# A change to a kernel

A Trainium2 kernel in raw Bass. Each change is traced through the code before it is run; then its result is given, and at the end why.

## The inputs

From the reference program:

~~~python
kernel_name = 'mk_gnn_ffn_d1_gnn_r8_1947c7'
~~~

The reference program's inputs, by name, type and shape:

~~~text
x: float32 [2500, 512]
src: int32 [40000]
dst: int32 [40000]
L0_gnn_W_e: float32 [8, 512, 64]
L0_gnn_W_r: float32 [8, 512, 64]
L0_gnn_a: float32 [8, 320]
L0_ffn_Wg: float32 [512, 8]
L0_ffn_W1: float32 [8, 512, 256]
L0_ffn_b1: float32 [8, 256]
L0_ffn_W2: float32 [8, 256, 512]
L0_ffn_b2: float32 [8, 512]
~~~

## The kernel

This version passes the check below. Parts that the changes do not touch are left out, as marked.

~~~python
from contextlib import ExitStack
import concourse.bass as bass
from concourse import mybir
F32 = mybir.dt.float32
BF16 = mybir.dt.bfloat16
I32 = mybir.dt.int32
U32 = mybir.dt.uint32
U16 = mybir.dt.uint16
ALU = mybir.AluOpType
ACT = mybir.ActivationFunctionType
AX_X = mybir.AxisListType.X
P = 128
N = 2500
F = 512
NB = -(-N // P)
TAIL = N - (NB - 1) * P
HEADS = 8
D = F // HEADS
CH = F // P
E = 40000
EROWS = 80
EC = E // EROWS
Q = 336
GT = 4
G = Q // GT
STRIPS = 14
TG = G // STRIPS
SQ = Q // STRIPS
L = SQ * P
LC = GT * P
TW = F + HEADS
RADIX = 4096
PAD = RADIX - 1
TOP = (NB * P - 1) * RADIX + PAD
SLOPE = 0.2
EPS = 1e-5
BIG = 1.0e30
EXPERTS = 8
HID = 256
HCH = HID // P
NT = (2 * N + EXPERTS * (P - 1)) // P
STAT_LAG = 4
STAT_PARTS = (slice(0, 4), slice(4, 12), slice(12, NB))
RING, FLAT, LRING, SOON = 5, 3, 4, 1
ORDER = [(tg, st) for tg in range(TG) for st in range(STRIPS)]
KEY_TURNS = ((16, "r", 0), (16, "e", 2), (18, "r", 0), (18, "e", 3))
assert EROWS * EC == E and Q * P >= E + (NB - 1) * (P - 1) and STRIPS * TG == G and EROWS <= 96 and EC <= F
AHEAD = 6
HOME = GT * TW + F
WIDE_AT = (GT - 1) * TW
ROWS_ROOM = 2 * CH * LC * 2 + (RING - FLAT) * HOME
# ... lines 52 to 57 stand in the diff
    ap = ap.unsqueeze(axis)
    shape = list(ap.shape)
    shape[axis] = n
    return ap.to_broadcast(shape)
class Space:
    def __init__(self, nc, ctx):
        self.nc, self.ctx = nc, ctx
    def sb(self, name, shape, dt=F32):
        return self.ctx.enter_context(self.nc.sbuf_tensor(name, shape, dt))
    def ps(self, name, shape, dt=F32):
        return self.ctx.enter_context(self.nc.psum_tensor(name, shape, dt))
class Chain:
    def __init__(self, sem):
        self.sem, self.count = sem, 0
    def on(self, eng):
        def link(ins):
            self.mark(ins)
            eng.wait_ge(self.sem, self.count)
        return link
    def mark(self, ins):
        self.count += 1
        ins.then_inc(self.sem, 1)
def settle_roots(dve, link, mv, var, root, rstd, shift):
    link(dve.reciprocal(rstd, root))
    link(dve.tensor_tensor(rstd, rstd, var, ALU.mult))
    link(dve.tensor_tensor(root, rstd, root, ALU.add))
    link(dve.tensor_scalar(root, root, 0.5, None, ALU.mult))
    link(dve.reciprocal(rstd, root))
    return dve.scalar_tensor_tensor(shift, mv, -1.0, rstd, ALU.mult, ALU.mult)
def project_and_sort(nc, k, sem, x, src, dst, we, wr, a, table_d, both_d, he_d, local_d):
    x_sb, hrs = k["x_sb"], k["hrs"]
    XB, SB, XT, AR = 6, 6, 4, 4
    with ExitStack() as ctx:
        s = Space(nc, ctx)
        part_of = lambda n: k["rows"][:, n * CH * F:(n + 1) * CH * F]
        w_e = part_of(0).rearrange("p (c f) -> p c f", c=CH)
        w_r = part_of(1).rearrange("p (c f) -> p c f", c=CH)
        a_all = s.sb("a_all", [P, HEADS, 4 * D])
        prod = part_of(2).rearrange("p (c h d) -> p c h d", c=CH, h=HEADS)
        lin = s.sb("lin", [P, CH, 2 * HEADS])
        dif = s.sb("dif", [P, CH, HEADS])
        st = s.sb("st", [P, NB, 6])
        mv = s.sb("mv", [P, NB, 2])
# ... lines 101 to 130 left out
        turn_in = s.sb("key_turn_in", [P, F])
# ... lines 132 to 144 left out
        lines_made, ident_made, number_made, window_made, made = sem("lines_made"), sem("ident_made"), sem("number_made"), sem("window_made"), sem("constants_made")
# ... lines 146 to 152 left out
        loaded, tail_clear = sem("edges_loaded"), sem("tail_clear")
# ... lines 154 to 157 left out
        def on_sync(sp):
            sp.dma_start(src_i[:, :], src.rearrange("(p t) -> p t", t=EC)).then_inc(loaded, 16)
            sp.dma_start(dst_i[:, :], dst.rearrange("(p t) -> p t", t=EC)).then_inc(loaded, 16)
# ... lines 161 to 181 left out
            for b in range(NB):
                sp.wait_ge(he_ready, b + 1)
                sp.dma_start(he_d[b * P:(b + 1) * P, :], he[:, b % 2, :]).then_inc(he_out[b % 2], 16)
# ... lines 185 to 191 left out
            for n in range(LRING):
                tg, st = ORDER[n]
                sp.dma_start(k["spread"][:, n, :], local_d[st * TG + tg, :].partition_broadcast(P)).then_inc(k["locals_in"][n], 16)
        def on_gpsimd(pool):
            link = Chain(made).on(pool)
# ... lines 197 to 223 left out
            for t in range(TG + 1):
                link(pool.affine_select(out=k["pick"][:, t, :, 0:STRIPS, :], in_=k["pick"][:, t, :, 0:STRIPS, :],
                                        compare_op=ALU.not_equal, fill=1.0, base=-t,
                                        pattern=[[0, CH], [-TG, STRIPS], [0, 2]], channel_multiplier=1))
# ... lines 228 to 239 left out
            for n in range(SOON):
                tg, st = ORDER[n]
                q = (st * TG + tg) * GT
                for t in range(GT):
                    wide = t == GT - 1
                    pool.indirect_dma_start(k["gd"][:, n, t * TW:HOME if wide else (t + 1) * TW], None, both_d if wide else table_d,
                                            bass.IndirectOffsetOnAxis(ap=k["target"][:, q + t:q + t + 1], axis=0)).then_inc(k["rows_in"][n], 16)
        def on_scalar(act):
# ... lines 248 to 251 left out
            def tally(t):
                if t == 0:
                    act.wait_ge(loaded, 32)
# ... lines 255 to 260 left out
            def normalise(b):
                act.wait_ge(normed, 1 + sum(b >= cols.start for cols in STAT_PARTS[1:]))
# ... lines 263 to 325 left out
        def on_tensor(pe):
# ... lines 327 to 379 left out
            def key_point(b, product, c):
                if (b, product, c) in KEY_TURNS:
                    turn_key(KEY_TURNS.index((b, product, c)))
# ... lines 383 to 403 left out
        def on_vector(dve):
            link = k["dve_chain"].on(dve)
            mark = k["dve_chain"].mark
            at = [0]
            def prepare(n, first):
                cols = STAT_PARTS[n]
                if first:
                    for b in range(cols.start, cols.stop):
                        if b % 4 == 0:
                            dve.wait_ge(xin[b // 4], 16 if b < 16 else 32)
                        dve.bn_stats(st[:, b, :], x_sb[:, b, :]).then_inc(stats, 1)
                    dve.wait_ge(stats, 2 * cols.start + len(range(cols.start, cols.stop)))
                    for b in range(cols.start, cols.stop):
                        dve.bn_aggr(mv[:, b, :], st[:, b, :]).then_inc(stats, 1)
# ... lines 418 to 446 left out
            def exchange(h, mirror=False, out=None):
                had = key[at[0]]
                if out is None:
                    at[0] = 1 - at[0]
                    out = key[at[0]]
# ... lines 452 to 463 left out
            def turn_squares():
                had = key[at[0]]
                at[0] = 1 - at[0]
                link(dve.transpose(key[at[0]][:, :], had[:, :]))
            def sign_for(m, out=None):
                had = key[at[0]]
                if out is None:
                    at[0] = 1 - at[0]
                    out = key[at[0]]
# ... lines 473 to 479 left out
            def come_back(n):
                dve.nop().then_inc(key_out, 1)
                dve.wait_ge(key_turned, n + 1)
                link(dve.tensor_copy(key[at[0]][:, :], k_ps[:, :]))
# ... lines 484 to 502 left out
            def insert_pads():
# ... lines 504 to 510 left out
                now = key[at[0]][pads, :]
# ... lines 512 to 516 left out
            dve.wait_ge(loaded, 32)
# ... lines 518 to 565 left out
            link(dve.scalar_tensor_tensor(k["target"][:, :], pad_b, float(-PAD), part_b, ALU.mult, ALU.add))
# ... lines 567 to 569 left out
            link(dve.tensor_scalar(is_pad, part, float(PAD), None, ALU.is_equal))
            link(dve.tensor_scalar(part, whole, 12, P - 1, ALU.logical_shift_right, ALU.bitwise_and))
            dve.wait_ge(xn_ready, NB)
            link(dve.scalar_tensor_tensor(k["local_rows"][:, :], is_pad, float(P), part, ALU.mult, ALU.add))
            dve.nop().then_inc(extracted, 1)
            link(dve.tensor_scalar(part, whole, 12, None, ALU.logical_shift_right))
            link(dve.scalar_tensor_tensor(segment[:, :], part, 2.0, is_pad, ALU.mult, ALU.add))
            dve.nop().then_inc(key_out, 1)
            mark(dve.tensor_tensor(k["runs"][:, 1:F], segment[:, 1:F], segment[:, 0:F - 1], ALU.is_equal))
            split_lins()
            link(dve.tensor_scalar(k["tile_block_i"][:, :], whole_b, 19, None, ALU.logical_shift_right))
            link(dve.tensor_scalar(part_b, whole_b, 12, P - 1, ALU.logical_shift_right, ALU.bitwise_and))
            link(dve.scalar_tensor_tensor(k["local"][:, :], pad_b, float(P), part_b, ALU.mult, ALU.add))
            dve.wait_ge(key_turned, 6)
            link(dve.tensor_tensor(k["runs"][:, 0:1], segment[:, 0:1], k_ps[:, 0:1], ALU.is_equal))
            link(dve.memset(k["runs"][0:1, 0:1], 0.0))
            dve.wait_ge(k["dve_chain"].sem, k["dve_chain"].count)
            dve.nop().then_inc(extracted, 1)
        return dict(sync=on_sync, gpsimd=on_gpsimd, scalar=on_scalar, tensor=on_tensor, vector=on_vector)
def score_edges(nc, k, sem, a, table_d, both_d, local_d, he_d, early_d):
    PICK_AT, LEAD_AT = 2, 2 + TG + 1
    hrs, lins, att = k["hrs"], k["lins"], k["att"]
    raw, heads, cin = k["raw_a"], k["heads"], k["cin"]
    with ExitStack() as ctx:
        s = Space(nc, ctx)
        half = 2 * CH * LC
        ab, uv = (k["rows"][:, n * half:(n + 1) * half].rearrange("p (r c j) -> p r c j", r=2, c=CH) for n in range(2))
        gd_more = k["rows"][:, 2 * half:].rearrange("p (r w) -> p r w", w=HOME)
        home_of = lambda n: k["gd"][:, n % RING, :] if n % RING < FLAT else gd_more[:, n % RING - FLAT, :]
        rows_of = lambda n: home_of(n)[:, 0:GT * TW].rearrange("p (t w) -> p t w", w=TW)
        spread = k["spread"]
        hot = s.sb("hot_t", [P, 2, LC], BF16)
        home = k["x_sb"][:, :, :].rearrange("p b f -> p (b f)")[:, FLAT * HOME:]
        first = home[:, 0:LC]
        lin_sum = s.sb("lin_sum", [P, GT, HEADS])
        extra = s.sb("extra", [P, 2, GT, CH, 16, 2])
        spare = extra[0:1, :, :, :, :, :].rearrange("p r t c s h -> p (r t c s h)")
        hm = spare[:, 0:4 * P].rearrange("p (n c h s) -> p n c h s", n=4, c=CH, h=2)
        run = spare[:, 4 * P:6 * P].rearrange("p (n c h s) -> p n c h s", n=2, c=CH, h=2)
        al = s.sb("al", [P, L])
        pen = s.sb("pen", [P, L + 1], BF16)
        lead = s.sb("lead", [P, L], BF16)
        fw = s.sb("fw", [P, L])
# ... lines 613 to 618 stand in the diff
        lin_ps = s.ps("lin_ps", [P, 2, F])
        lin_row = lin_ps[:, 0, :]
        picked = sem("runs_picked")
        got, locs = k["rows_in"], k["locals_in"]
        lin_summed = sem("lin_summed")
        hots, gathered, dready, dturned = sem("hot_ready"), sem("src_rows"), sem("diff_ready"), sem("diff_turned")
# ... lines 625 to 630 stand in the diff
        order = ORDER
        use = lambda n, t: GT * n + t + min(max(n - PICK_AT + 1, 0), TG + 1)
        def on_sync(sp):
            def keep_early(n):
                tg, st = order[n]
# ... lines 636 to 641 stand in the diff
                sp.dma_start(spread[:, n % LRING, :], local_d[st * TG + tg, :].partition_broadcast(P)).then_inc(locs[n % LRING], 16)
                keep_early(n - LRING)
            for n in range(G - LRING, G):
                keep_early(n)
            sp.wait_ge(dturned, CH * G)
            sp.wait_ge(extras, G)
# ... lines 648 to 656 stand in the diff
                r = n % RING
                if n >= RING:
                    pool.wait_ge(dturned, CH * (n - RING) + CH)
                    pool.wait_ge(extras, n - RING + 1)
                    pool.wait_ge(early_out[r], 16 * (n // RING))
                q = (st * TG + tg) * GT
                for t in range(GT):
# ... lines 664 to 669 stand in the diff
            pool.wait_ge(extras, G)
# ... lines 671 to 677 stand in the diff
            link = k["dve_chain"].on(dve)
            mark = k["dve_chain"].mark
            def one_hot(n):
                dve.wait_ge(locs[n % LRING], 16 * (n // LRING + 1))
                dve.tensor_scalar(hot[:, n % 2, :], spread[:, n % LRING, :], k["line"][:, :], None, ALU.is_equal).then_inc(hots, 1)
            def subtract(n, t):
                if t == 0:
                    dve.wait_ge(got[n % RING], 16 * GT * (n // RING + 1))
                dve.wait_ge(gathered, GT * n + t + 1)
                row = rows_of(n)[:, t, 0:F]
                dve.tensor_tensor(row, row, gs_ps[:, use(n, t) % 3, :], ALU.subtract).then_inc(dready, 1)
            def times(n, c):
                dve.wait_ge(ur, CH * n + c + 1)
                dve.tensor_tensor(uv[:, n % 2, c, :], uv[:, n % 2, c, :], ab[:, n % 2, c, :], ALU.mult).then_inc(vr, 1)
            def sum_lin(n):
                dve.tensor_reduce(lin_sum[:, :, :], lin_ps[:, n % 2, 0:GT * 3 * HEADS].rearrange("p (t i h) -> p t h i", t=GT, i=3),
                                  AX_X, ALU.add).then_inc(lin_summed, 1)
            def add_lin(n):
                tg, st = order[n]
                if tg >= 2 and st == 0:
                    dve.wait_ge(red, STRIPS * (tg - 1))
                dve.wait_ge(lin_summed, n + 1)
                dve.tensor_tensor(extra[:, tg % 2, :, :, st, :], lin_sum[:, :, :].rearrange("p t (c h) -> p t c h", c=CH),
                                  rows_of(n)[:, :, F:TW].rearrange("p t (c h) -> p t c h", c=CH), ALU.add).then_inc(extras, 1)
            def penalties(t):
                n = t + PICK_AT
                width = LC if t < TG else 1
                dve.wait_ge(picked, t + 1)
                dve.tensor_scalar(pen[:, t * LC:t * LC + width], gs_ps[:, (use(n, 0) - 1) % 3, 0:width], -1.0, BIG,
                                  ALU.add, ALU.mult).then_inc(dready, 1)
            def lead_penalties(tg):
                lo, hi = tg * LC, (tg + 1) * LC
                if tg == 0:
                    dve.wait_ge(dready, use(TG + PICK_AT, 0))
                    mark(dve.memset(lead[:, 0:1], 0.0))
                    link(dve.tensor_tensor_scan(lead[:, 1:hi], pen[:, 1:hi], pen[:, 1:hi], 0.0, ALU.min, ALU.min))
                else:
                    link(dve.tensor_tensor_scan(lead[:, lo:hi], pen[:, lo:hi], pen[:, lo:hi], lead[:, lo - 1:lo], ALU.min, ALU.min))
                if tg == TG - 1:
                    mark(dve.tensor_tensor(ends[:, 0:1], lead[:, L - 1:L], pen[:, 0:1], ALU.add))
                    link(dve.tensor_tensor(ends[:, 2:3], lead[:, L - 1:L], pen[:, L:L + 1], ALU.add))
            def strip_scores(tg, step):
                lo, hi = tg * LC, (tg + 1) * LC
# ... lines 721 to 733 left out
            for n in range(G + 2):
                if 0 <= n - PICK_AT <= TG:
# ... lines 736 to 757 left out
                if 0 <= n - LEAD_AT < TG:
# ... lines 759 to 767 left out
            dve.tensor_reduce(k["through"][:, :], k["not_before"][:, :], AX_X, ALU.add).then_inc(k["ends_counted"], 1)
            for step in range(4):
                strip_scores(TG - 1, step)
            dve.wait_ge(k["dve_chain"].sem, k["dve_chain"].count)
# ... lines 772 to 787 left out
            for tg in range(TG - 1, -1, -1):
                lo, hi = tg * LC, (tg + 1) * LC
                link(dve.scalar_tensor_tensor(fw[:, lo:hi], lead[:, lo:hi], carry[:, 0:1], fw[:, lo:hi], ALU.add, ALU.max))
                after = carry[:, 1:2] if tg == TG - 1 else fw[:, hi:hi + 1]
# ... lines 792 to 794 left out
        def on_tensor(pe):
            pe.wait_ge(k["extracted"], 3)
            def pick(t):
# ... lines 798 to 800 left out
                width = LC if t < TG else 1
                pe.matmul(gs_ps[:, i % 3, 0:width], k["pick"][:, t, :, :, :].rearrange("p c s h -> p (c s h)"),
                          k["runs"][:, 0:width], start=True, stop=True).then_inc(picked, 1)
            def blocks_of(n):
                tg, st = order[n]
                q = (st * TG + tg) * GT
# ... lines 807 to 810 left out
            def fetch(n, t, blk):
                pe.wait_ge(hots, n + 1)
# ... lines 813 to 815 left out
                for piece in range(3):
                    pe.matmul(gs_ps[:, use(n, t) % 3, :], h, hrs[:, bass.ds(blk, 1), piece, :].rearrange("p a f -> p (a f)"),
# ... lines 818 to 820 left out
                pe.matmul(lin_ps[:, n % 2, t * 3 * HEADS:(t + 1) * 3 * HEADS], h,
                          lins[:, bass.ds(blk, 1), :, :].rearrange("p a i f -> p (a i f)"),
# ... lines 823 to 831 left out
            def reduce(n):
                tg, st = order[n]
                if st == 0 and tg >= 1:
                    pe.wait_ge(kept, tg)
                column = slice(30 - 2 * st, 62 - 2 * st)
                final = st == STRIPS - 1
# ... lines 838 to 843 left out
                for c in range(CH):
                    if n == G - 1 or c == 0:
                        pe.wait_ge(vr, CH * n + (c + 1 if n == G - 1 else CH))
                    last = pe.matmul(sc_ps[32 * c:32 * (c + 1), :], heads[:, column], uv[:, n % 2, c, :],
                                     start=(st == 0), stop=final, tile_position=(0, 32 * c), skip_group_check=True)
                last.then_inc(red, 1)
            for n in range(G + 2):
                if n < G:
                    blocks = blocks_of(n)
                if 0 <= n - PICK_AT <= TG:
# ... lines 854 to 869 left out
            for n in range(TG):
                tg = TG - 1 - n
# ... lines 872 to 878 left out
        def on_scalar(act):
# ... lines 880 to 898 left out
            for n in range(TG):
                tg = TG - 1 - n
# ... lines 901 to 906 left out
            act.wait_ge(att_turned, TG)
            act.copy(att[:, 0:GT, :, :, :].rearrange("p t c s h -> p (t c s h)"), d_ps[:, (TG - 1) % 2, :]).then_inc(att_kept, 1)
        return dict(sync=on_sync, gpsimd=on_gpsimd, scalar=on_scalar, tensor=on_tensor, vector=on_vector)
def sum_messages(nc, k, sem, x, he_d, early_d, wg, w1, w2):
    RING, ROWS = 4, AHEAD
    GB = 4
    x_sb, acc, att = k["x_sb"], k["acc"], k["att"]
    accs = acc.rearrange("p (b h w) -> p b h w", h=HEADS, w=HW)
    st = k["st"]
    with ExitStack() as ctx:
        s = Space(nc, ctx)
        g = k["msg_rows"].rearrange("p r (t c h d) -> p r t c h d", t=GT, c=CH, h=2)
        msg = s.sb("msg", [P, RING, GT * HEADS * HW])
        msgs = msg[:, :, :].rearrange("p r (t c h w) -> p r t c h w", t=GT, c=CH, h=2)
        halves = msg[:, :, :].rearrange("p r (t j w) -> p r t j w", t=GT, j=2)
        hot = s.sb("hot", [P, RING, GT, P])
        small = s.sb("small", [P, NB * HEADS + CH * 32 + 32 + P])
        rden = small[:, 0:NB * HEADS].rearrange("p (b h) -> p b h", h=HEADS)
        mv = s.sb("mv2", [P, NB, 2])
        var = s.sb("var2", [P, NB])
        root = s.sb("root2", [P, NB])
        through_i = s.sb("tiles_through_i", [1, P], I32)
        wg_sb = small[:, NB * HEADS:NB * HEADS + CH * 32].rearrange("p (c e) -> p c e", c=CH)
        sum_parts = small[:, NB * HEADS + CH * 32:NB * HEADS + CH * 32 + 32]
        averages = small[:, NB * HEADS + CH * 32 + 32:]
        lt = hot[:, 0:2, :, :].rearrange("p r t n -> p r (t n)")
        xt = msg[:, 0:2, 0:CH * GB * P].rearrange("p r (c n) -> p r c n", c=CH)
        m_ps = s.ps("m_ps", [P, SLOTS, 2, F])
        t_ps = s.ps("t_ps2", [P, 2, F])
        g_ps = s.ps("g_ps", [P, NB + 1, EXPERTS])
        l_ps = m_ps[:, 0, :, :]
        half_of = lambda ap: ap.rearrange("p (j h) w -> p j (h w)", j=2)
        hots, summed = sem("m_weights_then_hots"), sem("m_tiles_summed_and_one")
        made = sem("m_made")
        got = k["msg_rows_in"]
        xback, clear = sem("x_back"), sem("x_tail_clear")
        freed, evacuated, ends, opened = sem("slot_free"), sem("block_out"), sem("ends_turned_then_ready"), sem("tile_may_be_summed")
        turns, slots, through, none, ends_counted = k["turns"], k["slots"], k["through"], k["none"], k["ends_counted"]
        att_turned, att_kept = k["att_turned"], k["att_kept"]
        rden_ready, scaled, xadd, stats = sem("rden_ready"), sem("acc_scaled"), sem("x_added"), sem("stats2")
        rready, rdone, wgin, gate_made = sem("var_ready2"), sem("root_done2"), sem("wg_in"), sem("gate_constants")
        tp, xt_ready, gated = sem("x_turned2"), sem("xt_ready2"), sem("gated")
        scaled_act, wg_mean, wg_centred = sem("acc_scaled_by_act"), sem("wg_mean"), sem("wg_centred")
        SCALED_BY_ACT = (2, 4, 7, 9, 12, 14)
# ... lines 951 to 958 stand in the diff
        def on_sync(sp):
            def open_group(n):
                q = first_tile(n)
                _, turn = nc.values_load_multi_w_load_instructions(
                    turns[0:1, q:q + GT], engines=[mybir.EngineType.SP], min_val=1, max_val=NB,
                    skip_runtime_bounds_check_because="NB less a tile's block, which is below NB, in 16 bits")
                sp.wait_ge(hots, 2 * (n + 1))
                for t in range(GT - 1, -1, -1):
                    sp.wait_ge(made, GT * n + GT - t)
                    sp.wait_ge(freed, turn[t])
                    sp.nop().then_inc(opened, 1)
            sp.wait_ge(ends_counted, 1)
            for done in range(G):
                open_group(done)
                n = done + ROWS
                if n >= G:
# ... lines 975 to 980 stand in the diff
                        sp.wait_ge(clear, 1)
                    rows = P if b < NB - 1 else TAIL
                    sp.dma_start(x_sb[0:rows, b, :], x[b * P:b * P + rows, :]).then_inc(xback, 16)
                if b == NB and rest == 0:
                    sp.wait_ge(gate_made, 1)
                    sp.dma_start(wg_sb[:, :, 0:EXPERTS], wg.rearrange("(c p) e -> p c e", p=P)).then_inc(wgin, 16)
            sp.wait_ge(made, GT * G)
            win = k["weights_in"]
            for e in range(EXPERTS):
                sp.dma_start(k["w1_sb"][:, e, :, :], w1[e, :, :].rearrange("(c p) h -> p c h", p=P)).then_inc(win, 16)
                sp.dma_start(k["w2_sb"][:, e, :, :], w2[e, :, :].rearrange("(c p) f -> p c f", p=P)).then_inc(win, 16)
        def on_gpsimd(pool):
            pool.wait_ge(att_turned, TG)
            pool.memset(wg_sb[:, :, :], 0.0).then_inc(gate_made, 1)
            pool.memset(sum_parts[:, :], 0.0).then_inc(gate_made, 1)
            pool.memset(averages[:, :], 1.0 / F).then_inc(gate_made, 1)
            pool.wait_ge(gate_made, 3)
            for c in range(CH):
                pool.affine_select(out=sum_parts[:, :], in_=sum_parts[:, :], compare_op=ALU.not_equal, fill=1.0,
                                   base=-32 * c, pattern=[[-1, 32]], channel_multiplier=1).then_inc(gate_made, 1)
# ... lines 1001 to 1007 stand in the diff
            pool.wait_ge(rden_ready, 1)
            for b in range(NB):
                if b in SCALED_BY_ACT:
                    continue
                if b >= FIRST:
                    pool.wait_ge(rden_ready, 2)
                row = accs[:, b, :, 0:D]
                pool.tensor_tensor(row, row, bcast(rden[:, b, :], 2, D), ALU.mult).then_inc(scaled, 1)
        def on_scalar(act):
            act.wait_ge(ends, 2)
            for o in range(NB):
                end = act.value_load(through_i[0:1, o:o + 1], min_val=1, max_val=Q + 1)
                act.wait_ge(summed, end)
                sums = m_ps[:, slot_of(o), :, 0:HEADS // 2 * HW]
                act.copy(half_of(accs[:, o, :, :]), sums).then_inc(evacuated, 1)
                if o + SLOTS < NB:
                    act.wait_ge(evacuated, o + 1)
                    act.copy(sums, none[:, :].unsqueeze(2).to_broadcast([P, 2, HEADS // 2 * HW])).then_inc(freed, 1)
            def turned(b):
                act.wait_ge(tp, b + 1)
                group, t = b // GB, b % GB
                if group >= 2 and t == 0:
                    act.wait_ge(logit, group - 1)
                act.copy(xt[:, group % 2, :, t * P:(t + 1) * P],
                         t_ps[:, b % 2, :].rearrange("p (c n) -> p c n", c=CH)).then_inc(xt_ready, 1)
            def keep(group):
                act.wait_ge(logit, group + 1)
                if group >= 2:
                    act.wait_ge(gated, group - 1)
                act.copy(lt[:, group % 2, :], l_ps[:, group % 2, :]).then_inc(kept, 1)
            act.wait_ge(rden_ready, 1)
            for b in SCALED_BY_ACT:
                for h in range(HEADS):
                    last = act.activation(accs[:, b, h, 0:D], accs[:, b, h, 0:D], ACT.Copy, scale=rden[:, b, h:h + 1])
                last.then_inc(scaled_act, 1)
            act.activation(root[:, 0:1], k["line"][:, :], ACT.Sqrt)
            for b in range(NB):
                turned(b)
                if b % GB == 1 and b > GB:
                    keep(b // GB - 1)
            keep(NB // GB - 1)
            act.wait_ge(rready, 1)
            act.activation(root[:, :], var[:, :], ACT.Sqrt).then_inc(rdone, 1)
        def on_vector(dve):
            link = k["dve_chain"].on(dve)
            mark = k["dve_chain"].mark
            dve.wait_ge(att_turned, TG)
            dve.wait_ge(att_kept, TG - 1)
            for o in range(SLOTS):
                dve.memset(m_ps[:, slot_of(o), :, 0:HEADS // 2 * HW], 0.0).then_inc(freed, 1)
            def weigh(n, t):
                r, tg, strip = n % RING, (G - 1 - n) % TG, (G - 1 - n) // TG
                weight = att[:, tg * GT + t, :, strip, :]
                if 0 < GT * n + GT - 1 - t < GT * (AHEAD + 2):
                    dve.wait_ge(made, GT * n + GT - 1 - t)
                dve.tensor_tensor(msgs[:, r, t, :, :, 0:D], g[:, n % ROWS, t, :, :, :], bcast(weight, 3, D),
                                  ALU.mult).then_inc(made, 1)
            for n in range(G):
                r, tg, strip = n % RING, (G - 1 - n) % TG, (G - 1 - n) // TG
# ... lines 1067 to 1069 left out
                if n < TG:
                    dve.wait_ge(att_kept, n + 1)
                dve.tensor_tensor(hot[:, r, :, :], bcast(k["iota"][:, :], 1, GT), bcast(k["local"][:, q:q + GT], 2, P),
                                  ALU.is_equal).then_inc(hots, 1)
                dve.tensor_copy(msgs[:, r, :, :, :, D], att[:, tg * GT:(tg + 1) * GT, :, strip, :]).then_inc(hots, 1)
                dve.wait_ge(got[n % ROWS], rows_landed(n))
                dve.wait_ge(loaded[n % ROWS], row_loaded(n))
# ... lines 1077 to 1095 left out
            for b in range(NB + STAT_LAG):
# ... lines 1097 to 1100 left out
                if b < NB:
                    if b in SCALED_BY_ACT:
                        dve.wait_ge(scaled_act, SCALED_BY_ACT.index(b) + 1)
                    else:
                        dve.wait_ge(scaled, b + 1 - sum(c < b for c in SCALED_BY_ACT))
                    row = x_sb[:, block_at(b), :].rearrange("p (h d) -> p h d", h=HEADS)
                    dve.tensor_tensor(row, row, accs[:, b, :, 0:D], ALU.add).then_inc(xadd, 1)
                if b >= STAT_LAG:
                    c = b - STAT_LAG
                    dve.wait_ge(xadd, c + 1)
                    dve.bn_stats(st[:, c, :], x_sb[:, block_at(c), :]).then_inc(stats, 1)
            dve.wait_ge(stats, NB)
            for c in range(NB):
                dve.bn_aggr(mv[:, c, :], st[:, c, :]).then_inc(stats, 1)
# ... lines 1115 to 1120 left out
        def on_tensor(pe):
# ... lines 1122 to 1124 left out
            for n in range(G):
# ... lines 1126 to 1129 left out
                for t in range(GT - 1, -1, -1):
                    pe.wait_ge(opened, GT * n + GT - t)
                    for j in range(2):
                        last = pe.matmul(m_ps[:, bass.ds(slot[t], 1), j, 0:HEADS // 2 * HW].rearrange("p a f -> p (a f)"),
                                         hot[:, r, t, :], halves[:, r, t, j, :], start=False, stop=True, skip_group_check=True)
                    last.then_inc(summed, 1)
            def logits(group):
                pe.wait_ge(xt_ready, (group + 1) * GB)
                if group == 0:
                    pe.wait_ge(wg_centred, 1)
                if group >= 2:
                    pe.wait_ge(kept, group - 1)
                for c in range(CH):
                    last = pe.matmul(l_ps[32 * c:32 * (c + 1), group % 2, :], wg_sb[:, c, :], xt[:, group % 2, c, :],
                                     start=True, stop=True, tile_position=(0, 32 * c), skip_group_check=True)
                last.then_inc(logit, 1)
            def turn_back(group):
                pe.wait_ge(kept, group + 1)
                for t in range(GB):
                    last = pe.matmul(g_ps[:, block_at(group * GB + t), :], lt[:, group % 2, t * P:(t + 1) * P], sum_parts[:, 0:EXPERTS],
# ... lines 1150 to 1170 left out
def route(nc, k, sem, xn_d, b1, b2):
    with ExitStack() as ctx:
# ... lines 1173 to 1199 left out
        order = s.sb("order_of", [P, 2 * NB, 2], BF16)
# ... lines 1201 to 1208 left out
        second = s.sb("second", [P, NT])
# ... lines 1210 to 1218 left out
        with nc.Block() as block:
# ... lines 1220 to 1232 left out
            def _(pool):
# ... lines 1234 to 1239 left out
                pool.tensor_copy(order[:, :, :], bcast(order_i[:, :], 2, 2)).then_inc(ids, 1)
# ... lines 1241 to 1269 left out
            def _(dve):
# ... lines 1271 to 1314 left out
                link(dve.tensor_tensor(parts[:, 0, :, :, :], in_tile[:, :, :, :], bcast(order[:, :, :], 2, NT2 // 2), ALU.mult))
# ... lines 1316 to 1335 left out
                link(dve.tensor_scalar(second[:, :], taken[:, 0, :], float(NB) + 0.5, float(-NB * P), ALU.is_ge, ALU.mult))
                link(dve.scalar_tensor_tensor(whose[:, :], taken[:, 0, :], float(P), taken[:, 1, :], ALU.mult, ALU.add))
                link(dve.tensor_scalar(whose[:, :], whose[:, :], float(-P), None, ALU.add))
                link(dve.tensor_tensor(second[:, :], whose[:, :], second[:, :], ALU.add))
                link(dve.tensor_scalar(k["slots"][:, :, 0], second[:, :], 0.0, None, ALU.max))
                link(dve.scalar_tensor_tensor(empty[:, :], taken[:, 0, :], 0.5, empty[:, :], ALU.is_lt, ALU.mult))
                dve.tensor_tensor(k["slots"][:, :, 1], whose[:, :], empty[:, :], ALU.add)
def experts(nc, k, sem, xn_d, pairs_d):
    R = 4
    w1, w2, b1, b2 = k["w1_sb"], k["w2_sb"], k["b1_sb"], k["b2_sb"]
    with ExitStack() as ctx:
# ... lines 1347 to 1367 left out
        def expert_of(n, engine):
            _, (e,) = nc.values_load_multi_w_load_instructions(
                k["tile_expert"][0:1, bass.ds(n, 1)], engines=[engine], min_val=0, max_val=EXPERTS - 1,
# ... lines 1371 to 1381 left out
        def on_gpsimd(pool):
            def gather(n, r):
                if isinstance(n, int) and n < R:
                    where = k["slots"].bitcast(U32)[:, n, 0:1]
                else:
                    pool.tensor_copy(token[:, r:r + 1], k["slots"][:, bass.ds(n, 1), 0]).then_inc(gix, 1)
# ... lines 1388 to 1390 left out
                pool.indirect_dma_start(xr[:, r, :], None, xn_d,
                                        bass.IndirectOffsetOnAxis(ap=where, axis=0)).then_inc(got[r], 16)
            def scatter(n, r, i):
                if not (isinstance(i, int) and i == 0):
                    pool.wait_ge(y_out[r], 16 * i)
                pool.tensor_copy(pair[:, r:r + 1], k["slots"][:, bass.ds(n, 1), 1]).then_inc(six, 1)
# ... lines 1397 to 1399 left out
                pool.indirect_dma_start(pairs_d, bass.IndirectOffsetOnAxis(ap=pair[:, r:r + 1], axis=0),
# ... lines 1401 to 1418 left out
        def on_tensor(pe):
# ... lines 1420 to 1438 left out
            def down(n, j):
# ... lines 1440 to 1443 left out
                for c in range(HCH):
                    last = pe.matmul(y_ps[:, j, :], ht[:, j, c, :],
                                     w2[:, bass.ds(e, 1), c, :].rearrange("p a f -> p (a f)"),
# ... lines 1447 to 1459 left out
        def on_scalar(act):
# ... lines 1461 to 1463 left out
            def step(n, r, i):
                j = r % 2
                known = isinstance(n, int)
                if not (known and n >= NT):
# ... lines 1468 to 1470 left out
                    act.copy(up_w[:, j, :, :], w1[:, bass.ds(e, 1), :, :].rearrange("p a c h -> p (a c) h")).then_inc(up_ready, 1)
# ... lines 1472 to 1512 left out
        def on_vector(dve, add_lower_rows):
            weigh_choices(dve)
            dve.wait_ge(k["weights_in"], 16 * (2 * EXPERTS + 2))
            def step(n, r, i):
                j = r % 2
                known = isinstance(n, int)
                if not (known and (n == 0 or n > NT)):
# ... lines 1520 to 1522 left out
                    dve.tensor_copy(bias[:, 1 - j, :], b1[:, bass.ds(e, 1), :].rearrange("p a h -> p (a h)")).then_inc(bias_ready, 1)
                if not (known and n < 2):
# ... lines 1525 to 1529 left out
                    dve.tensor_tensor(y[:, q, :], y_ps[:, j, :],
                                      b2[:, bass.ds(e, 1), :].rearrange("p a f -> p (a f)"), ALU.add).then_inc(y_ready, 1)
# ... lines 1532 to 1542 left out
def combine(nc, k, sem, y_out, depth, pairs_d, out):
    x_sb, high = k["x_sb"], k["high_rows"]
    G, AHEAD_BLOCKS, PAIR = 4, 6, 2
# ... lines 1546 to 1566 left out
    def on_sync(sp):
# ... lines 1568 to 1588 left out
        for b in range(0, NB, PAIR):
            own = [c for c in range(b, b + PAIR) if c in OWN]
            sp.wait_ge(added, high_adds(OWN.index(own[-1])))
            if len(own) < PAIR:
                sp.wait_ge(kept, DIAGS + sum(c < b + PAIR for c in TENSOR))
# ... lines 1594 to 1596 left out
            else:
                sp.dma_start(out[b * P:(b + 1) * P, :], x_sb[:, b, :]).then_inc(stored, 16)
                sp.dma_start(out[(NB - 1) * P:N, :], x_sb[0:TAIL, NB - 1, :]).then_inc(stored, 16)
        sp.wait_ge(stored, 16 * (NB // PAIR + 1))
        for r in range(depth):
            sp.wait_ge(y_out[r], 16 * len(range(r, NT, depth)))
    def on_scalar(act):
        act.wait_ge(k["shared"], 1)
        for i, b in enumerate(TENSOR):
            for c in range(2):
                act.activation(diag[:, i, c, :], k["ident"][:, :], ACT.Copy, scale=k["share"][:, c, b:b + 1]).then_inc(kept, 1)
        for i, b in enumerate(TENSOR):
            act.wait_ge(weighed, i + 1)
            act.copy(x_sb[:, b, :], o_ps[:, i % 2, :]).then_inc(kept, 1)
    def on_tensor(pe):
        pe.wait_ge(kept, DIAGS)
        pe.wait_ge(low_in, lows_landed(len(PARTS)))
        for i, b in enumerate(TENSOR):
            if i >= 2:
                pe.wait_ge(kept, DIAGS + i - 1)
            pe.matmul(o_ps[:, i % 2, :], k["ident"][:, :], x_sb[:, b, :], start=True, stop=False)
            pe.matmul(o_ps[:, i % 2, :], diag[:, i, 0, :], low(b, b + 1)[:, 0, :], start=False, stop=False)
            pe.wait_ge(high_in[b // (2 * G)], 32)
            pe.matmul(o_ps[:, i % 2, :], diag[:, i, 1, :], high[:, b, :], start=False, stop=True).then_inc(weighed, 1)
    def add(dve, rows, c, b):
        dve.scalar_tensor_tensor(x_sb[part(b), b, :], rows[part(b), :], k["share"][part(b), c, b:b + 1],
                                 x_sb[part(b), b, :], ALU.mult, ALU.add).then_inc(added, 1)
    def add_first_lows(dve):
        dve.wait_ge(low_in, lows_landed(len(PARTS)))
        for b in OWN[:AHEAD_BLOCKS]:
            add(dve, low(b, b + 1)[:, 0, :], 0, b)
    def on_vector(dve):
        for i, b in enumerate(OWN):
            dve.wait_ge(high_in[b // (2 * G)], 32)
            dve.wait_ge(added, low_adds(i))
            add(dve, high[:, b, :], 1, b)
            if i + AHEAD_BLOCKS < len(OWN):
                after = OWN[i + AHEAD_BLOCKS]
                add(dve, low(after, after + 1)[:, 0, :], 0, after)
    return dict(sync=on_sync, scalar=on_scalar, tensor=on_tensor, vector=on_vector, lower_rows=add_first_lows)
def kernel_body(nc, x, src, dst, we, wr, a, wg, w1, b1, w2, b2, out):
    dram = lambda name, shape, dt: nc.dram_tensor(name, shape, dt, kind="Internal").ap()
    table_d = dram("table_d", [NB * P, TW], F32)
# ... lines 1640 to 1646 stand in the diff
        s = Space(nc, ctx)
        sem = lambda name: ctx.enter_context(nc.semaphore(name))
        k = dict(
            ident=s.sb("ident", [P, P]),
            iota=s.sb("iota", [P, P]),
            line=s.sb("line", [P, 1]), st=s.sb("st_x", [P, NB, 6]), x_sb=s.sb("x_sb", [P, NB, F]),
            logits=s.sb("logits", [P, NB, EXPERTS]),
            move=s.sb("move_of_rows", [P, NB]), rstd=s.sb("rstd_of_rows", [P, NB]),
        )
        big = s.sb("big", [P, ROOM + ROWS_ROOM])
        w_at = ROOM + ROWS_ROOM - EXPERTS * (CH * HID + HCH * F)
        k["w1_sb"] = big[:, w_at:w_at + EXPERTS * CH * HID].rearrange("p (e c h) -> p e c h", e=EXPERTS, c=CH)
        k["w2_sb"] = big[:, w_at + EXPERTS * CH * HID:].rearrange("p (e c f) -> p e c f", e=EXPERTS, c=HCH)
        k["gathered"] = big[:, NB * F:w_at]
        k["xn"] = k["high_rows"] = big[:, 0:NB * F].rearrange("p (b f) -> p b f", f=F)
        k["weights_in"] = sem("expert_weights_then_low_rows_in")
        k["xn_ready"] = sem("xn_ready2")
        k["dve_chain"] = Chain(sem("dve_chain"))
        k["xn_out"] = sem("xn_out")
        with ExitStack() as graph:
            e = Space(nc, graph)
            room = big[:, 0:ROOM]
            k.update(
                target=e.sb("target", [P, Q], U32), local=e.sb("local", [P, Q]), tile_block_i=e.sb("tile_block_i", [P, Q], I32),
                hrs=room[:, :].bitcast(BF16).rearrange("p (b t f) -> p b t f", b=NB, t=3),
                acc=room[:, 0:NB * HEADS * HW],
                att=room[:, NB * HEADS * HW:NB * HEADS * HW + SQ * CH * 32].rearrange("p (t c s h) -> p t c s h", t=SQ, c=CH, h=2),
            )
# ... lines 1675 to 1680 stand in the diff
                k.update(
                    pick=e.sb("pick", [P, TG + 1, CH, 16, 2], BF16),
                    lins=e.sb("lins", [P, NB, 3, HEADS], BF16),
                    runs=e.sb("runs", [P, F], BF16),
                    raw_a=e.sb("raw_a", [P, 2, CH]), heads=e.sb("heads", [P, 62]),
                    cin=e.sb("cin", [1, 2, CH, 16, 2]),
                    through=e.sb("tiles_through", [P, 1]), none=e.sb("no_sums", [P, 1]),
                    ends_counted=sem("turns_then_ends_counted"),
                )
                flat = k["x_sb"][:, :, :].rearrange("p b f -> p (b f)")
                rows_end = FLAT * HOME
                k["gd"] = flat[:, 0:rows_end].rearrange("p (r w) -> p r w", r=FLAT)
                k["spread"] = flat[:, rows_end + LC:rows_end + LC + LRING * LC // 2].bitcast(BF16).rearrange("p (r j) -> p r j", r=LRING)
                locals_at = rows_end + LC + LRING * LC // 2
                k["local_rows"] = flat[:, locals_at:locals_at + F // 2].bitcast(BF16)
                k["not_before"] = flat[:, locals_at + F // 2:locals_at + F // 2 + Q]
                k["turns"] = k["pick"].rearrange("p t c s h -> p (t c s h)").bitcast(U16)[0:1, 0:Q]
                k["slots"] = k["pick"].rearrange("p t c s h -> p (t c s h)").bitcast(U16)[0:1, Q:2 * Q]
                k["rows_in"], k["locals_in"] = [sem(f"rows_in{j}") for j in range(RING)], [sem(f"locals_in{j}") for j in range(LRING)]
                sort_on = project_and_sort(nc, k, sem, x, src, dst, we, wr, a, table_d, both_d, he_d, local_d)
                score_on = score_edges(nc, k, sem, a, table_d, both_d, local_d, he_d, early_d)
                messages_on = sum_messages(nc, k, sem, x, he_d, early_d, wg, w1, w2)
                with nc.Block() as block:
                    @block.sync
                    def _(sp):
                        sort_on["sync"](sp)
                        score_on["sync"](sp)
                        messages_on["sync"](sp)
                    @block.gpsimd
                    def _(pool):
                        sort_on["gpsimd"](pool)
                        score_on["gpsimd"](pool)
                        messages_on["gpsimd"](pool)
                    @block.scalar
                    def _(act):
                        sort_on["scalar"](act)
                        score_on["scalar"](act)
                        messages_on["scalar"](act)
                    @block.tensor
                    def _(pe):
                        sort_on["tensor"](pe)
                        score_on["tensor"](pe)
                        messages_on["tensor"](pe)
# ... lines 1724 to 1783 left out
~~~

## The check

Each version is built for the chip and then run in the instruction-level simulator with its race detector on. The run must end, and the outputs must be finite and agree with the reference within bounds. A version can fail by a data race, a semaphore race, a deadlock, NaN or inf, wrong values, a read of memory that it has not written, or a refusal by the build. The simulator fills memory that was never written with NaN and refuses most reads of bytes that still belong to an earlier tile.

## Change 1, to the kernel above

~~~diff
--- before.py
+++ after.py
@@ -52,6 +52,10 @@
 ROOM = NB * 3 * F // 2
 SLOTS = 2
 HW = D + 1
+EVERY = 4
+TWICE = G // EVERY
+def twice_early(n):
+    return n % EVERY == 0
 def message_tile(n):
     return (G - 1 - n) * GT
 def bcast(ap, axis, n):
@@ -613,6 +617,7 @@
         fpart = s.sb("fpart", [P, TG])
         ends = s.sb("ends", [P, 4])
         carry = s.sb("carry", [P, 2])
+        second = s.sb("second_early", [P, F])
         gs_ps = s.ps("gs_ps", [P, 3, F])
         d_ps = s.ps("d_ps", [P, 2, LC])
         sc_ps = s.ps("sc_ps", [P, LC])
@@ -625,6 +630,7 @@
         abr, ur, vr, red, extras = sem("abs_ready"), sem("u_ready"), sem("v_ready"), sem("reduced"), sem("extras_ready")
         kept = sem("strip_kept")
         early_out = [sem(f"early_out{j}") for j in range(RING)]
+        second_in, second_out = k["second_in"], sem("second_early_out")
         ask, rows_up, cols_down = sem("carry_ask"), sem("carry_rows"), sem("carry_cols")
         shift_done, exped, att_turned, att_kept = sem("max_subtracted"), sem("exped"), sem("att_turned"), sem("att_kept")
         k.update(att_turned=att_turned, att_kept=att_kept)
@@ -636,6 +642,11 @@
                 lo = (st * TG + tg) * P
                 sp.wait_ge(got[n % RING], 16 * GT * (n // RING + 1))
                 sp.dma_start(early_d[lo:lo + P, :], home_of(n)[:, GT * TW:]).then_inc(early_out[n % RING], 16)
+                group = st * TG + tg
+                if twice_early(group):
+                    at = (G + group // EVERY) * P
+                    sp.wait_ge(second_in, 16 * (1 + sum(twice_early(s * TG + t) for t, s in order[:n])))
+                    sp.dma_start(early_d[at:at + P, :], second[:, :]).then_inc(second_out, 16)
             for n in range(LRING, G):
                 tg, st = order[n]
                 sp.wait_ge(hots, n - LRING + 1)
@@ -648,9 +659,13 @@
             sp.wait_ge(red, G)
             for j in range(RING):
                 sp.wait_ge(early_out[j], 16 * len(range(j, G, RING)))
+            sp.wait_ge(second_out, 16 * TWICE)
             for n in range(AHEAD):
                 lo = message_tile(n) // GT * P
                 sp.dma_start(k["msg_rows"][:, n, (GT - 1) * F:], early_d[lo:lo + P, :]).then_inc(k["msg_row_loaded"][n], 16)
+                if twice_early(G - 1 - n):
+                    at = (G + (G - 1 - n) // EVERY) * P
+                    sp.dma_start(k["msg_rows"][:, n, (GT - 2) * F:(GT - 1) * F], early_d[at:at + P, :]).then_inc(k["msg_row_loaded"][n], 16)
         def on_gpsimd(pool):
             for n in range(SOON, G):
                 tg, st = order[n]
@@ -664,6 +679,11 @@
                     wide = t == GT - 1
                     pool.indirect_dma_start(home_of(n)[:, t * TW:HOME if wide else (t + 1) * TW], None, both_d if wide else table_d,
                                             bass.IndirectOffsetOnAxis(ap=k["target"][:, q + t:q + t + 1], axis=0)).then_inc(got[r], 16)
+                group = st * TG + tg
+                if twice_early(group):
+                    pool.wait_ge(second_out, 16 * sum(twice_early(s * TG + t) for t, s in order[:n])) if n >= EVERY else None
+                    pool.indirect_dma_start(second[:, :], None, he_d,
+                                            bass.IndirectOffsetOnAxis(ap=k["target"][:, q + GT - 2:q + GT - 1], axis=0)).then_inc(second_in, 16)
             for j in range(FLAT, RING):
                 pool.wait_ge(early_out[j], 16 * len(range(j, G, RING)))
             pool.wait_ge(dturned, CH * G)
@@ -671,7 +691,7 @@
             pool.wait_ge(red, G)
             for n in range(AHEAD):
                 q = message_tile(n)
-                for t in range(GT - 1):
+                for t in range(GT - 1 - twice_early(G - 1 - n)):
                     pool.indirect_dma_start(k["msg_rows"][:, n, t * F:(t + 1) * F], None, he_d,
                                             bass.IndirectOffsetOnAxis(ap=k["target"][:, q + t:q + t + 1], axis=0)).then_inc(k["msg_rows_in"][n], 16)
         def on_vector(dve):
@@ -951,8 +971,9 @@
         logit, kept = sem("logit_parts_done"), sem("logit_parts_kept")
         first_tile = message_tile
         loaded = k["msg_row_loaded"]
-        rows_landed = lambda n: 16 * (GT - 1) * (n // ROWS + 1)
-        row_loaded = lambda n: 16 * (n // ROWS + 1)
+        early = lambda n: 1 + twice_early(G - 1 - n)
+        rows_landed = lambda n: 16 * sum(GT - early(m) for m in range(n % ROWS, n + 1, ROWS))
+        row_loaded = lambda n: 16 * sum(early(m) for m in range(n % ROWS, n + 1, ROWS))
         slot_of = lambda o: (o + 1) % SLOTS
         block_at = lambda i: NB - 1 - i
         FIRST = NB - SLOTS
@@ -975,6 +996,10 @@
                     continue
                 r, lo = n % ROWS, first_tile(n) // GT * P
                 sp.dma_start(g[:, r, GT - 1, :, :, :].rearrange("p c h d -> p (c h d)"), early_d[lo:lo + P, :]).then_inc(loaded[r], 16)
+                if early(n) == 2:
+                    at = (G + (G - 1 - n) // EVERY) * P
+                    sp.wait_ge(made, GT * (n - ROWS) + 2)
+                    sp.dma_start(g[:, r, GT - 2, :, :, :].rearrange("p c h d -> p (c h d)"), early_d[at:at + P, :]).then_inc(loaded[r], 16)
                 b, rest = divmod(n - 2 * AHEAD, 3)
                 if 0 <= b < NB and rest == 0:
                     if b == NB - 1:
@@ -1001,7 +1026,7 @@
                 pool.wait_ge(gate_made, c + 4)
             for n in range(AHEAD, G):
                 r, q = n % ROWS, first_tile(n)
-                for t in range(GT - 2, -1, -1):
+                for t in range(GT - 1 - early(n), -1, -1):
                     pool.wait_ge(made, GT * (n - ROWS) + GT - t)
                     pool.indirect_dma_start(g[:, r, t, :, :, :].rearrange("p c h d -> p (c h d)"), None, he_d,
                                             bass.IndirectOffsetOnAxis(ap=k["target"][:, q + t:q + t + 1], axis=0)).then_inc(got[r], 16)
@@ -1640,7 +1665,7 @@
     both_d = dram("both_d", [NB * P, TW + F], F32)
     he_d = dram("he_d", [NB * P, F], F32)
     local_d = dram("local_d", [G, LC], BF16)
-    early_d = dram("early_d", [G * P, F], F32)
+    early_d = dram("early_d", [(G + TWICE) * P, F], F32)
     xn_d = dram("xn_d", [NB * P, F], F32)
     pairs_d = dram("pairs_d", [(2 * NB + NT) * P, F], F32)
     with ExitStack() as ctx:
@@ -1675,6 +1700,7 @@
             k["rows"] = big[:, ROOM:]
             k["msg_rows"] = k["rows"][:, 0:AHEAD * GT * F].rearrange("p (r w) -> p r w", r=AHEAD)
             k["msg_rows_in"] = [sem(f"m_rows_in{r}") for r in range(AHEAD)]
+            k["second_in"] = sem("second_early_in")
             k["msg_row_loaded"] = [sem(f"m_row_loaded{r}") for r in range(AHEAD)]
             with ExitStack() as scoring:
                 e = Space(nc, scoring)
~~~

### Trace

**Step 1. The diff in order.**
- Constants: `EVERY = 4`, `TWICE = G // EVERY`, `twice_early(n)`.
- `score_edges` allocates `second`, [P, F] F32, 2048 bytes per partition. It takes `second_in` from `k` and makes `second_out`.
- `keep_early` on SP: for a chosen group, wait on `second_in`, store `second` to a new row block of `early_d`, increment `second_out`.
- SP tail: wait `second_out`, then the extra loads into `msg_rows` slot t = 2.
- Pool loop from `SOON`: an extra gather of `he_d` into `second`, incrementing `second_in`.
- Pool preload of messages: one gather fewer for chosen groups.
- `sum_messages`: `rows_landed` and `row_loaded` become sums; SP makes one more load, Pool one gather fewer.
- `early_d` grows to (G + TWICE) * P rows; semaphore `second_in` is created in `kernel_body`.

**Step 2. Which groups are chosen.** G = 84, TG = 6, STRIPS = 14, TWICE = 21. The group is `st * TG + tg`, chosen when it is a multiple of 4. Groups 0, 4, ..., 80 are 21 in number, matching TWICE. In `ORDER` with tg = 0 the groups are 0, 6, 12, 18, 24, ..., so n = 0, 2, 4, ..., 12 are chosen; tg = 2 takes odd st, tg = 4 takes even st, and odd tg takes none. That is 7 + 7 + 7 = 21. The tuple unpacking `for t, s in order[:n]` gives t = tg and s = st, so the counts use the right group. The last block is (84 + 20) * 128 up to 105 * 128, the end of `early_d`.

**Step 3. Does `second` fit?** Bytes per partition live in the scoring scope:
- The top dictionary: 512 + 512 + 4 + 480 + 40960 + 640 + 80 + 80 = 43268.
- `big`: ROOM = 15360 and ROWS_ROOM = 8192 + 5184 = 13376, so 28736 floats are 114944 bytes; the sum is 158212.
- `target`, `local`, `tile_block_i`: 4032, giving 162244.
- `pick` 1792, `lins` 960, `runs` 1024, `raw_a` 32, `heads` 248, `cin` 1024, `through` and `none` 8: 167332.
- `score_edges`: 2048 + 128 + 4096 + 12288 + 6146 + 6144 + 12288 + 24 + 16 + 8 = 43186, giving 210518.
- `second`: 2048, giving 212566.

The Trainium skill's SBUF page leaves about 208 KiB after the descriptor scratch, in practice about 212,800 bytes. The remainder is about 250 bytes. Rounding each tensor to 32 bytes would add about 202. It fits narrowly; the allocator's own rounding is not shown.

**Step 4. Who increments `second_in`?** The name is new, so only diff lines can use it. The sole increment is in the Pool loop:
`for n in range(SOON, G):` ... `if twice_early(group):` ... `.then_inc(second_in, 16)`.
SOON = 1, so n starts at 1. The gathers of n = 0 are issued in `project_and_sort` under `for n in range(SOON):`. That printed loop gathers only the GT tiles into `gd`, incrementing `rows_in`. n = 0 is group 0, which is chosen. Is there a second-row gather for it anywhere? None appears in the diff, so there are 20 gathers against 21 stores.

**Step 5. First trips on both engines.** Pool:
- n = 1, group 6: not chosen.
- n = 2, group 12: chosen; n < EVERY, so no `second_out` wait. It gathers into `second`, and `second_in` reaches 16.
- n = 3, group 18: not chosen.
- n = 4, group 24: chosen, n >= EVERY. `order[:4]` holds chosen n = 0 and 2, so `pool.wait_ge(second_out, 32)` precedes its gather.

SP:
- loop n = 4 calls `keep_early(0)`: waits `second_in` >= 16 * (1 + 0) = 16. That is met by the gather for n = 2. It stores group 12's row in the place of group 0, and `second_out` reaches 16.
- loop n = 5 calls `keep_early(1)`: no second store.
- loop n = 6 calls `keep_early(2)`: waits `second_in` >= 16 * (1 + 1) = 32.

Pool needs `second_out` = 32, which only the store in `keep_early(2)` brings. SP needs `second_in` = 32, which only Pool's gather for n = 4 brings. Values stay at 16 and 16.

**Step 6. Can anything free the pair?** Both engines run their queues in order here, and each wait stands before the instruction that the other needs. No other instruction names either semaphore in an increment; the tail waits for `16 * TWICE` only read. Pool never reaches n = 5, so rows for later groups never arrive, and PE and DVE stop behind `rows_in`. The cycle depends on no timing.

**Step 7. Could a race come first?** Up to the stop, `second` has one writer (n = 2) and one reader, which waits for the full 16. Does the early read of `he_d` at n = 2 follow its stores? The stores increment `he_out`; the lines holding any wait on it are left out, so this stays undecided. The store to `early_d` block G + 0 is disjoint from every other. The missing n = 0 gather would also give a wrong row, but the run stops before it is consumed.

**Step 8. The message half.** Chosen message groups have (83 - n) % 4 == 0, that is n = 3, 7, 11, .... For these `early(n)` is 2, so Pool starts at t = 1 and SP loads t = 3 and t = 2. The n = 3 preload makes two gathers, and `rows_landed(3)` = 32 and `row_loaded(3)` = 32, agreeing. For n = 7, slot 1, `rows_landed(7)` sums n = 1 (3 gathers) and n = 7 (2) to 80, and `row_loaded(7)` = 16 * 3 = 48, agreeing. Reuse of t = 2 waits `made` >= 4 * (n - 6) + 2; tiles are weighed from t = 3 down, so the second product is the reader of t = 2. The gather column `q + GT - 2` is the same tile. This half is consistent.

**Step 9. Weighing.** The closed cycle of step 5 holds on every schedule. The narrow SBUF fit and the unseen ordering of `he_d` are only possible faults. The wrong row for group 0 comes later than the stop. The forecast is a deadlock: Pool at n = 4 waiting for `second_out` 32, SP in `keep_early(2)` waiting for `second_in` 32.

Verdict before the run: it deadlocks (chance of passing: 2 in 100).

### Result

The version failed with a data race.

~~~text
RaceCondition: Single-core race (core 0)
WRITE(second_early) without proper synchronization with prior op READ(key_turn_in) which is DVE instruction #439, but this WRITE is only synchronized with DVE instructions through #438. The current op is SDMA packets on SWDGE queue 0 (qPoolDynamic) engines 0,1,2,3,4,5,6,7,8,9,10,11,12,13,14,15 (#32 on engine 0).
Prior Instruction I-28201 : DVE TensorCopy out=[dt.int32@big_set+19456:[[28736, 128], [1, 512]]] in=[dt.float32@key_turn_in_set:[[512, 128], [1, 512]]]  update:S[dve_chain]++1
Current Instruction I-2685 :  PL DMACopy out=[dt.float32@second_early_set:[[512, 128], [1, 512]]] in=[dt.float32@he_d_set:[[512, 2560], [1, 512]], dt.uint32@target_set+50:[[336, 128], [1, 1]], R[Pool_last_index_2683]] queue=qPoolDynamic mode=Copy oob_is_err=True cce_op=AluOpType.bypass single_packet=False ant_dge_precooked=False  update:S[second_early_in]+=16
~~~

## Trying a fix

Pool's gather for n = 2 (group 12, column 48 + 2 = 50 of target) writes second_early. Its bytes reuse key_turn_in of the left sort scope, which DVE #439, a TensorCopy, still reads. Pool is ordered only through #438, likely the write of target. The added second buffer set this off. Pool must wait for extracted 3, incremented after DVE drains dve_chain. The same slip stands at the other end: averages and mv2 reuse bytes of second, and Pool never waits for its last store. A wait for 16 * TWICE before the message memsets supplies that. Steps 4 and 5 also hold: group 0 lacks a gather, and n = 2 needs second_out 16. One gather before the loop and an unconditional wait pair 21 gathers with 21 stores.

~~~diff
--- before.py
+++ after.py
@@ -668,4 +668,7 @@
                     sp.dma_start(k["msg_rows"][:, n, (GT - 2) * F:(GT - 1) * F], early_d[at:at + P, :]).then_inc(k["msg_row_loaded"][n], 16)
         def on_gpsimd(pool):
+            pool.wait_ge(k["extracted"], 3)
+            pool.indirect_dma_start(second[:, :], None, he_d,
+                                    bass.IndirectOffsetOnAxis(ap=k["target"][:, GT - 2:GT - 1], axis=0)).then_inc(second_in, 16)
             for n in range(SOON, G):
                 tg, st = order[n]
@@ -682,7 +685,8 @@
                 group = st * TG + tg
                 if twice_early(group):
-                    pool.wait_ge(second_out, 16 * sum(twice_early(s * TG + t) for t, s in order[:n])) if n >= EVERY else None
+                    pool.wait_ge(second_out, 16 * sum(twice_early(s * TG + t) for t, s in order[:n]))
                     pool.indirect_dma_start(second[:, :], None, he_d,
                                             bass.IndirectOffsetOnAxis(ap=k["target"][:, q + GT - 2:q + GT - 1], axis=0)).then_inc(second_in, 16)
+            pool.wait_ge(second_out, 16 * TWICE)
             for j in range(FLAT, RING):
                 pool.wait_ge(early_out[j], 16 * len(range(j, G, RING)))
~~~

Pool now passes every DVE access of the sort before second is written. keep_early(0) finds 16 and frees n = 2; keep_early(2) finds 32 and frees n = 4, each needing only rows already requested. No space is added. The remaining risks are left-out accesses to the reused bytes by other engines, and whether the he_d stores are ordered before the gather. The message named neither, so a pass is more likely than not. Chance of passing: 77 in 100.

The patched version passed the check.

The run confirms that nothing deadlocks or races and that the values agree; it was not run on a chip. The patch cures both faults. "Pool must wait for extracted 3" is too strong: any increment ordered after the read of `key_turn_in` would remove the reported race, though other uses of those bytes may stand in left-out lines. Its place also holds back the n = 1 row gathers, which do not touch `second`; it could follow them. No run tested the wait for `16 * TWICE` alone. "The same slip stands at the other end" is not shown. No printed line places `averages` on the bytes of `second`, and DVE writes `mv2`, not Pool. Pool also already waits for the last `early_out` counts, whose stores SP issues after the last store from `second`. Within one ring a later packet's write comes after an earlier packet's read, so that read may already be ordered. "likely the write of target" guesses at left-out lines.

## Why change 1 failed

The rule is in the message and in the Trainium skill's architecture page: engines run independently, and unsynchronised access to one memory is a real hazard, whatever name the bytes carry. Before the change the early gathers of this phase went to `x_sb` and `big`, never to a fresh tensor of its own scope, so these gathers could not write the bytes of `key_turn_in`. A chip could lose key data, though the window may be short (not run).

The trace in hindsight. Step 7 went wrong: "Up to the stop, `second` has one writer (n = 2) and one reader". It looked only at accesses under the new name and assumed that the bytes had no earlier tenant. Step 3 added up the space but did not ask who held it before. The printed code shows the risk: `project_and_sort` and `score_edges` each allocate inside their own `with ExitStack() as ctx:`, and the engines run both phases in one `nc.Block()` with no barrier printed between them. The exact neighbour cannot be placed from the printed allocations, and some of Pool's waits in the sort phase stand in left-out lines, so the missing wait for DVE could be suspected but not proved.

The cycle in steps 5 and 6 recounts correctly: 32 wanted on both semaphores, 16 present. No run shows it, because the race at n = 2 is met earlier, so step 9 ranked it wrongly. The patched version pairs 21 gathers with 21 stores, and its run ends. The 21 groups and the message counts hold.

To carry over. When a change adds a tensor to a later phase whose scope reuses memory freed by an earlier one in the same block, check that its first writer is ordered, directly or through other waits, after the last accesses of every engine and DMA to the old tenants. Do this before following the new semaphores.
